# A change to a kernel

A Trainium2 kernel in Tile. Each change is traced through the code before it is run; then its result is given, and at the end why.

## The inputs

From the reference program:

~~~python
kernel_name = 'mk_gnn_ffn_d1_gnn_r8_42f988'
_drawn_inputs = setup_inputs
def setup_inputs(seed: int=0):
    np.random.seed(seed)
    _w = jnp.asarray
    def _rec_inputs():
        import jax
        import jax.numpy as jnp
        _gk = jax.random.key(seed)
        x = -0.0006008 + 1.001 * jax.random.normal(jax.random.fold_in(_gk, 1), (6250, 256), jnp.float32)
        src = jax.random.randint(jax.random.fold_in(_gk, 2), (100000,), 0, 6250, jnp.int32)
        dst = jax.random.randint(jax.random.fold_in(_gk, 3), (100000,), 0, 6250, jnp.int32)
        _o = jnp.argsort(dst, stable=True)
        src = src[_o]
        dst = dst[_o]
        return (x, src, dst)
    x, src, dst = _rec_inputs()
    def _L0_gnn_setup():
        import jax, jax.numpy as jnp
        import numpy as np
        N_NODES = 1250
        key = jax.random.key(seed)
        k1, k2, k3, k4 = jax.random.split(key, 4)
        h = jax.random.normal(k1, (N_NODES, 256), dtype=jnp.float32)
        edge_index = jax.random.randint(k2, (2, 40000), 0, N_NODES, dtype=jnp.int64)
        W = jax.random.normal(k3, (256, 512), dtype=jnp.float32) * (1.0 / np.sqrt(512.0))
        b = jax.random.normal(k4, (256,), dtype=jnp.float32) * 0.01
        return {'h': h, 'edge_index': edge_index, 'W': W, 'b': b}
    _L0_gnn_all = _L0_gnn_setup()
    _L0_gnn_in = {k: v for k, v in _L0_gnn_all.items() if k in ('W', 'b')}
    del _L0_gnn_all
    def _L0_ffn_setup():
        import jax, jax.numpy as jnp
        import numpy as np
        E = 8
        K = 2
        D = 256
        H = 512
        DOUT = 256
        EPS = 1e-05
        key = jax.random.key(seed)
        ks = jax.random.split(key, 9)
        s = 0.02
        return {'x': jax.random.normal(ks[0], (4, 1024, D), jnp.float32), 'gamma': 1.0 + 0.05 * jax.random.normal(ks[1], (D,), jnp.float32), 'beta': 0.05 * jax.random.normal(ks[2], (D,), jnp.float32), 'Wr': 0.01 * jax.random.normal(ks[3], (D, E), jnp.float32), 'br': jnp.zeros((E,), jnp.float32), 'W1': s * jax.random.normal(ks[4], (E, D, H), jnp.float32), 'b1': s * jax.random.normal(ks[5], (E, H), jnp.float32), 'W2': s * jax.random.normal(ks[6], (E, H, DOUT), jnp.float32), 'b2': s * jax.random.normal(ks[7], (E, DOUT), jnp.float32)}
    _L0_ffn_all = _L0_ffn_setup()
    _L0_ffn_in = {k: v for k, v in _L0_ffn_all.items() if k in ('gamma', 'beta', 'Wr', 'br', 'W1', 'b1', 'W2', 'b2')}
    del _L0_ffn_all
    return {'x': x, 'src': src, 'dst': dst, 'L0_gnn_W': _L0_gnn_in['W'], 'L0_gnn_b': _L0_gnn_in['b'], 'L0_ffn_gamma': _L0_ffn_in['gamma'], 'L0_ffn_beta': _L0_ffn_in['beta'], 'L0_ffn_Wr': _L0_ffn_in['Wr'], 'L0_ffn_br': _L0_ffn_in['br'], 'L0_ffn_W1': _L0_ffn_in['W1'], 'L0_ffn_b1': _L0_ffn_in['b1'], 'L0_ffn_W2': _L0_ffn_in['W2'], 'L0_ffn_b2': _L0_ffn_in['b2']}
def setup_inputs(seed=0):
    import zlib
    import numpy as np
    out = dict(_drawn_inputs(seed))
    spreads = {'L0_ffn_br': (0.0, 0.1)}
    factors = {'L0_gnn_b': 7.441,
     'L0_ffn_gamma': 7.443,
     'L0_ffn_beta': 6.444,
     'L0_ffn_b1': 8.0,
     'L0_ffn_b2': 5.237}
    for name, (base, spread) in spreads.items():
        noise = np.random.default_rng([zlib.crc32(name.encode()), seed]).standard_normal(out[name].shape)
        drawn = base * np.exp(spread * noise) if base else spread * noise
        out[name] = jnp.asarray(drawn.astype(out[name].dtype))
    for name, factor in factors.items():
        out[name] = (out[name] * factor).astype(out[name].dtype)
    return out
~~~

## The kernel

This version passes the check below. Parts that the changes do not touch are left out, as marked.

~~~python
from contextlib import ExitStack
import concourse.bass as bass
import concourse.tile as tile
from concourse import mybir
from concourse.masks import make_identity
from concourse._compat import with_exitstack
F32 = mybir.dt.float32
I32 = mybir.dt.int32
AF = mybir.ActivationFunctionType
ALU = mybir.AluOpType
AX = mybir.AxisListType
PSUM = bass.MemoryType.PSUM
DRAM = bass.MemoryType.DRAM
ET = mybir.EngineType
P = 128
EPS = 1e-5
C = 14
TB = 4
UB = 2
TG = 4
CW = 8
CAP = 64
XT = 3
GB = 3
XG = 16
@with_exitstack
def gnn_ffn_kernel(ctx: ExitStack, tc: tile.TileContext, x, x_cols, src, dst, gw_t, gb, gamma, beta,
                   wr, br, w1, b1, w2, b2, out):
    nc = tc.nc
    N, D = x.shape
    E = src.shape[0]
    NX, H = w1.shape[0], w1.shape[2]
    KD, KH = D // P, H // P
    NT = -(-N // P)
    TAIL = N - (NT - 1) * P
    EW = C * P
    W = -(-E // EW)
    WF = E // EW
    ER = E - WF * EW
    DA = D + 1
    HR = NT * P
    sizes = [TG] + [CW] * ((W - 4 * TG) // CW) + [TG] * 3
    assert sum(sizes) == W
    chunks = [(sum(sizes[:i]), n) for i, n in enumerate(sizes)]
    def share(nw):
        return P * nw // TG
    def more_at(nw):
        return NX * share(nw) + CAP
    def slot_number(nw):
        return more_at(nw) + XT * P
    SC = slot_number(CW) + CAP
    const = ctx.enter_context(tc.tile_pool(name="const", bufs=1))
    small = ctx.enter_context(tc.tile_pool(name="small", bufs=3))
    ps = ctx.enter_context(tc.tile_pool(name="ps", bufs=2, space=PSUM))
    dram = ctx.enter_context(tc.tile_pool(name="dram", bufs=1, space=DRAM))
    z_d = dram.tile([HR, D], F32, name="z_d")
    u_d = dram.tile([HR, D], F32, name="u_d")
    sums_d = [dram.tile([P, DA], F32, name=f"sums_d{i}") for i in range(2)]
    y_d = [dram.tile([slot_number(nw), D], F32, name=f"y_d{i}") for i, (_, nw) in enumerate(chunks)]
    AR = -(-(N + EW) // P)
    x1_d = dram.tile([W * P, D], F32, name="x1_d")
    acc_d = dram.tile([AR * P, DA], F32, name="acc_d")
    ident = const.tile([P, P], F32, name="ident")
    make_identity(nc, ident)
    ones = const.tile([P, P], F32, name="ones")
    nc.vector.memset(ones, 1.0)
    before = const.tile([P, NX, NX], F32, name="before")
    cols = ps.tile([P, 2 * P], F32, name="cols", bufs=1)
    lane = const.tile([P, 1], F32, name="lane")
    col = cols[:, :P]
    upper = const.tile([P, P], F32, name="upper")
    fast_pools = ctx.enter_context(ExitStack())
    edges = fast_pools.enter_context(tc.tile_pool(name="edges", bufs=1))
    rstd_x = edges.tile([P, NT], F32, name="rstd_x")
    u_pools = fast_pools.enter_context(ExitStack())
    u_pool = u_pools.enter_context(tc.tile_pool(name="u", bufs=2))
    x_t = u_pool.tile([P, NT, KD, P], F32, name="x_t", bufs=1)
    gc = u_pool.tile([P, 2 * KD, D], F32, name="gc", bufs=1)
    early_pools = ctx.enter_context(ExitStack())
    early = early_pools.enter_context(tc.tile_pool(name="early", bufs=2, side="right"))
    gw_sb = early.tile([P, 2 * KD, D], F32, name="gw_sb", bufs=1)
# ... lines 82 to 86 left out
    ej = early.tile([P, NX, NX], I32, name="ej", bufs=1)
    nc.gpsimd.iota(ej, pattern=[[-1, NX], [1, NX]], base=0, channel_multiplier=0)
    coli = early.tile([P, 2 * P], I32, name="coli", bufs=1)
    nc.gpsimd.iota(coli, pattern=[[1, 2 * P]], base=0, channel_multiplier=0)
    lanei = early.tile([P, 1], I32, name="lanei", bufs=1)
    nc.gpsimd.iota(lanei, pattern=[[1, 1]], base=0, channel_multiplier=1)
    def constants():
        nc.vector.tensor_scalar(before, ej, 0.0, None, op0=ALU.is_lt)
        nc.vector.tensor_copy(cols, coli)
        nc.vector.tensor_copy(lane, lanei)
        nc.vector.tensor_scalar(upper, col, lane, None, op0=ALU.is_gt)
    def root(a, n, width):
        r = small.tile([P, width], F32, name="root")
        nc.scalar.activation(r[:, :n], a[:, :n], AF.Sqrt)
        return r
    def rsqrt(y, a, r, n, width):
        nc.vector.reciprocal(y[:, :n], r[:, :n])
        t = small.tile([P, width], F32, name="newton")
        nc.vector.tensor_mul(t[:, :n], y[:, :n], y[:, :n])
        nc.vector.tensor_mul(t[:, :n], t[:, :n], a[:, :n])
        nc.vector.tensor_scalar(t[:, :n], t[:, :n], -0.5, 1.5, op0=ALU.mult, op1=ALU.add)
        nc.vector.tensor_mul(y[:, :n], y[:, :n], t[:, :n])
    def statistics(mv, t):
        st = small.tile([P, 6], F32, name="st")
        nc.vector.bn_stats(st, t)
        nc.vector.bn_aggr(mv, st)
    class Group:
        pass
    def load_x(pool, name, t0, n, width, bufs):
        full = n - 1 if t0 + n == NT and TAIL < P else n
        xt = pool.tile([P, width, D], F32, name=name, bufs=bufs)
        if full < n:
            nc.vector.memset(xt[:, full, :], 0.0)
            nc.sync.dma_start(xt[:TAIL, full, :], x[(t0 + full) * P:N, :])
        step = 1 if t0 == 0 and width == TB else TB
        for i in range(0, full, step):
            m = min(step, full - i)
            nc.sync.dma_start(xt[:, i:i + m, :],
                              x[(t0 + i) * P:(t0 + i + m) * P, :].rearrange("(t p) d -> p t d", p=P))
        return xt
    def rows_of(d, t0, n):
        return d[t0 * P:(t0 + n) * P, :].rearrange("(t p) d -> p t d", p=P)
    def center_weights(h):
        pc = ps.tile([P, D], F32, name="pm")
        for k in range(KD):
            nc.tensor.matmul(pc, ones, gw_sb[:, h * KD + k, :], start=(k == 0), stop=(k == KD - 1))
        for k in range(KD):
            nc.vector.scalar_tensor_tensor(gc[:, h * KD + k, :], pc, -1.0 / D, gw_sb[:, h * KD + k, :],
                                           op0=ALU.mult, op1=ALU.add)
    def product(t0, n, k0):
        pz = ps.tile([P, 2, D], F32, name="ph")
        for i in range(n):
            for k in range(KD):
                nc.tensor.matmul(pz[:, i, :], x_t[:, t0 + i, k, :], gc[:, k0 + k, :],
                                 start=(k == 0), stop=(k == KD - 1))
        return pz
    def z_statistics(t0, some):
        n = min(TB, NT - t0)
        if 0 in some:
            mvs[t0] = small.tile([P, TB, 2], F32, name="mv")
        for i in some:
            if i < n:
                statistics(mvs[t0][:, i, :], xts[t0][:, i, :])
    def z_deviations(t0):
        n = min(TB, NT - t0)
        a = small.tile([P, TB], F32, name="var_eps")
        nc.vector.tensor_scalar(a[:, :n], mvs[t0][:, :n, 1], EPS, None, op0=ALU.add)
        rsqrt(rstd_x[:, t0:t0 + n], a, root(a, n, TB), n, TB)
    def z_block(t0, between):
        n = min(TB, NT - t0)
        after = t0 + TB
        zt = early.tile([P, TB, D], F32, name="zt", bufs=3)
        for i in range(0, n, 2):
            m = min(2, n - i)
            pz = product(t0 + i, m, KD)
            for j in range(m):
                t = t0 + i + j
                nc.scalar.activation(zt[:, i + j, :], pz[:, j, :], AF.Identity, scale=rstd_x[:, t:t + 1])
            if i + m == n or t0 >= blocks[-3]:
                i0 = i if t0 >= blocks[-3] else 0
                nc.sync.dma_start(rows_of(z_d, t0 + i0, i + m - i0), zt[:, i0:i + m, :])
            if after in blocks:
                z_statistics(after, range(i, i + 2))
            if between:
                between.pop(0)()
        if after in blocks:
            z_deviations(after)
    src_i = const.tile([P, W, C], I32, name="src_i")
    dst_i = const.tile([P, W, C], I32, name="dst_i")
    wrong = const.tile([P, 6], F32, name="wrong")
    def load_edges():
        parts = []
        for idx, name in ((dst, "dst_r"), (src, "src_r")):
            r = early.tile([W, EW], I32, name=name, bufs=1)
            if ER:
                if idx is dst:
                    nc.gpsimd.iota(r, pattern=[[1, EW]], base=N, channel_multiplier=0)
                else:
                    nc.gpsimd.memset(r, 0)
                nc.sync.dma_start(r[WF:, :ER], idx[WF * EW:E].rearrange("(g j) -> g j", g=1))
            nc.sync.dma_start(r[:WF, :], idx[:WF * EW].rearrange("(g j) -> g j", g=WF))
            parts.append(r)
        follow = early.tile([W, 1], I32, name="follow", bufs=1)
        nc.vector.memset(follow, N + EW)
        nc.sync.dma_start(follow[:W - 1, :], bass.AP(tensor=dst.tensor, offset=dst.offset + EW,
                                                       ap=[[EW, W - 1], [1, 1]]))
        return parts, follow
    def place_edges(parts, follow):
        HC = C // 2
        fs = []
        for r, name in zip(parts, ("dst_f", "src_f")):
            f = early.tile([W, EW], F32, name=name, bufs=1)
            nc.gpsimd.tensor_copy(f, r)
            fs.append(f)
        def turn_edges(f, to, c0):
            pt = ps.tile([P, HC, W], F32, name="pm")
            for c in range(HC):
                nc.tensor.transpose(pt[:, c, :], f[:, (c0 + c) * P:(c0 + c + 1) * P], ident[:W, :W])
            nc.vector.tensor_copy(to.rearrange("p g c -> p c g")[:, c0:c0 + HC, :], pt)
        QE = EW // 4
        down = early.tile([W, QE], F32, name="down", bufs=1)
        def compare(i):
            at, n = i * QE, QE if i < 3 else QE - 1
            if i == 0:
                nc.vector.memset(wrong, 0.0)
            nc.vector.tensor_tensor(down[:, :n], fs[0][:, at + 1:at + 1 + n], fs[0][:, at:at + n], op=ALU.is_lt)
            if n < QE:
                nc.vector.tensor_tensor(down[:, n:], follow, fs[0][:, EW - 1:], op=ALU.is_lt)
            nc.vector.reduce_sum(wrong[:W, i:i + 1], down, axis=AX.X)
        return [lambda f=f, to=to, c0=c0: turn_edges(f, to, c0)
                for f, to in ((fs[1], src_i), (fs[0], dst_i)) for c0 in range(0, C, HC)], [lambda i=i: compare(i) for i in range(4)]
    start_i = edges.tile([1, W], I32, name="start_i")
    span_i = edges.tile([1, W], I32, name="span_i")
    bases = edges.tile([P, 2, W + 1], F32, name="bases")
    token = edges.tile([P, W], F32, name="token")
    tail_i = edges.tile([P, 2], I32, name="tail_i")
    wrongs = const.tile([1, 1], F32, name="wrongs")
    def place_windows():
        rows = early.tile([1, 2, W + 1], F32, name="rows", bufs=1)
        nc.vector.tensor_copy(rows[:, 0, :W], base_i)
        nc.vector.memset(rows[:, 0, 0:1], 0.0)
        nc.vector.memset(rows[:, 0, W:], float(N))
        nc.vector.memset(rows[:, 1, W:], 0.0)
        nc.vector.tensor_tensor(rows[:, 1, :W], rows[:, 0, 1:], rows[:, 0, :W], op=ALU.subtract)
        furthest = early.tile([1, W], F32, name="furthest", bufs=1)
        nc.vector.tensor_scalar(furthest, cols[0:1, :W], float(P - 1), float(N - P), op0=ALU.mult, op1=ALU.min)
        nc.vector.tensor_tensor(start_i, rows[:, 0, :W], furthest, op=ALU.min)
        nc.vector.tensor_scalar(span_i, rows[:, 1, :W], 0.0, float(P - 1), op0=ALU.max, op1=ALU.min)
        pb = ps.tile([P, 2, W + 1], F32, name="py", bufs=1)
        nc.tensor.matmul(pb, ones[0:1, :], rows, start=True, stop=True)
        nc.vector.tensor_copy(bases, pb)
    def place_rows():
        nc.vector.tensor_scalar(token, bases[:, 1, :W], lane, None, op0=ALU.is_gt)
        tail_f = early.tile([P, 2], F32, name="tail_f", bufs=1)
        nc.vector.tensor_tensor(tail_f[:, 0:1], bases[:, 0, W - 1:W], lane, op=ALU.add)
        nc.vector.tensor_scalar(tail_f[:, 1:2], tail_f[:, 0:1], float(N - 1), None, op0=ALU.min)
        nc.vector.tensor_copy(tail_i, tail_f)
    def check_windows():
        wide = early.tile([P, W], F32, name="wide", bufs=1)
        nc.vector.tensor_scalar(wide[:, :W - 1], bases[:, 1, :W - 1], float(P - 1), None, op0=ALU.is_gt)
        nc.vector.tensor_scalar(wide[:, W - 1:], bases[:, 1, W - 1:W], float(P), None, op0=ALU.is_gt)
        nc.vector.reduce_sum(wrong[:, 4:5], wide, axis=AX.X)
        nc.vector.tensor_scalar(wrong[:, 5:6], bases[:, 0, W - 2:W - 1], float(N - P), None, op0=ALU.is_gt)
    def sum_wrongs():
        pw = ps.tile([1, 6], F32, name="py", bufs=1)
        nc.tensor.matmul(pw, ones[:, 0:1], wrong, start=True, stop=True)
        nc.vector.reduce_sum(wrongs, pw, axis=AX.X)
    def u_stages():
        def load(B):
            B.x = load_x(u_pool, "xu", B.first, B.n, UB, 4)
        def one(B):
            B.ut = u_pool.tile([P, UB, D], F32, name="u_t", bufs=3)
            nc.vector.tensor_tensor(B.ut[:, :B.n, :], B.x[:, :B.n, :],
                                    gb_sb[:, None, :].to_broadcast([P, B.n, D]), op=ALU.add)
        def two(B):
            pu = product(B.first, B.n, 0)
            for i in range(B.n):
                t = B.first + i
                nc.vector.scalar_tensor_tensor(B.ut[:, i, :], pu[:, i, :], rstd_x[:, t:t + 1], B.ut[:, i, :],
                                               op0=ALU.mult, op1=ALU.add)
        def put(B):
            nc.sync.dma_start(rows_of(u_d, B.first, B.n), B.ut[:, :B.n, :])
        pairs = []
        for t0 in range(0, NT, UB):
            B = Group()
            B.first, B.n = t0, min(UB, NT - t0)
            pairs.append(B)
        for B in pairs[:3]:
            load(B)
        def step(t):
            if t + 3 < len(pairs):
                load(pairs[t + 3])
            if t < len(pairs):
                one(pairs[t])
                two(pairs[t])
            if t > 0:
                put(pairs[t - 1])
        return [lambda t=t: step(t) for t in range(len(pairs) + 1)]
    blocks = list(range(0, NT, TB))
    mvs, xts = {}, {}
    def load_block(t0):
        n = min(TB, NT - t0)
        xts[t0] = load_x(early, "xt", t0, n, TB, 6)
        nc.sync.dma_start(x_t[:, t0:t0 + n], x_cols[:, t0:t0 + n])
    base_i = early.tile([1, W], I32, name="base_i", bufs=1)
    for t0 in blocks[:4]:
        load_block(t0)
    edge_parts = load_edges()
    gb_sb = u_pool.tile([P, D], F32, name="gb_sb", bufs=1)
    nc.sync.dma_start(gb_sb, bass.AP(tensor=gb.tensor, offset=gb.offset, ap=[[0, P], [1, D]]))
    nc.sync.dma_start(base_i, bass.AP(tensor=dst.tensor, offset=dst.offset, ap=[[0, 1], [EW, W]]))
    steps, checks = place_edges(*edge_parts)
    steps = [constants, lambda: center_weights(0)] + steps + [place_windows, place_rows, *checks, check_windows, sum_wrongs]
    center_weights(1)
    z_statistics(0, range(TB))
    z_deviations(0)
    for t0 in blocks:
        if t0 + 4 * TB in blocks:
            load_block(t0 + 4 * TB)
        elif t0 == blocks[-3]:
            u_tasks = u_stages()
        z_block(t0, steps if t0 >= blocks[3] else None)
    assert not steps
    zero = u_pool.tile([CAP, D], F32, name="zero", bufs=1)
    nc.vector.memset(zero, 0.0)
    early_pools.close()
    br_sb = const.tile([P, NX], F32, name="br_sb")
    gamma_sb = const.tile([P, KD], F32, name="gamma_sb")
    beta_sb = const.tile([P, KD], F32, name="beta_sb")
    wr_sb = const.tile([P, KD, NX], F32, name="wr_sb")
    b1_sb = const.tile([P, NX, KH], F32, name="b1_sb")
    b2_sb = const.tile([P, NX, D], F32, name="b2_sb")
    def all_rows(row, dims):
        return bass.AP(tensor=row.tensor, offset=row.offset, ap=[[0, P], *dims])
    loads = [(br_sb, all_rows(br, [[1, NX]])), (gamma_sb, gamma),
             (beta_sb, beta), (wr_sb, wr.rearrange("(k p) e -> p k e", p=P)), (b1_sb, b1),
             (b2_sb, all_rows(b2, [[D, NX], [1, D]]))]
    loads += [(y_d[i][NX * share(nw):more_at(nw), :], zero) for i, (_, nw) in enumerate(chunks)]
    def weights(pool):
        w1_sb = pool.tile([P, NX, KD, H], F32, name="w1_sb", bufs=1)
        w2_sb = pool.tile([P, NX, KH, D], F32, name="w2_sb", bufs=1)
        parts = [(w1_sb[:, e], w1[e].rearrange("(k p) h -> p k h", p=P)) for e in range(NX)]
        parts += [(w2_sb[:, e], w2[e].rearrange("(k p) d -> p k d", p=P)) for e in range(NX)]
        return w1_sb, w2_sb, parts
    xg = [edges.tile([P, DA], F32, name=f"xg{i}") for i in range(XG)]
    for g in xg:
        nc.vector.memset(g[:, D:], 1.0)
    def variances(G):
        n = G.n
        G.a = small.tile([P, TG], F32, name="var_eps4")
        nc.vector.tensor_scalar(G.a[:, :n], G.mv[:, :n, 1], 1.0 + EPS, EPS * EPS, op0=ALU.mult, op1=ALU.add)
    def norms(G, work):
        n = G.n
        y = small.tile([P, TG], F32, name="rstd")
        rsqrt(y, G.a, G.root, n, TG)
        G.xn = []
        for i in range(n):
            xn = work.tile([P, D], F32, name="xn", bufs=min(n, TG))
            nc.vector.tensor_scalar(xn, G.x1[i], G.mv[:, i, 0:1], y[:, i:i + 1],
                                    op0=ALU.subtract, op1=ALU.mult)
            G.xn.append(xn)
        G.xn_t = work.tile([P, KD, TG, P], F32, name="xn_t", bufs=1)
    def roots(G):
        G.root = root(G.a, G.n, TG)
    def turn(G, k):
        pt = ps.tile([P, TG, P], F32, name="pm")
        for i in range(G.n):
            nc.tensor.transpose(pt[:, i, :], G.xn[i][:, k * P:(k + 1) * P], ident)
        nc.scalar.activation(G.xn_t[:, k, :G.n, :], pt[:, :G.n, :], AF.Identity,
                             bias=beta_sb[:, k:k + 1], scale=gamma_sb[:, k:k + 1])
    def route(G, work):
        n = G.n
        pl = ps.tile([P, TG, NX], F32, name="pm")
# ... lines 360 to 363 left out
        lg = small.tile([P, TG, NX], F32, name="lg", bufs=2)
        nc.vector.tensor_tensor(lg[:, :n], pl[:, :n], br_sb[:, None, :].to_broadcast([P, n, NX]),
                                op=ALU.add)
        top = small.tile([P, TG], F32, name="top")
        nc.vector.reduce_max(top[:, :n], lg[:, :n], axis=AX.X)
        less = small.tile([P, TG, NX], F32, name="less", bufs=2)
# ... lines 370 to 374 left out
        ahead = small.tile([P, TG, NX, NX], F32, name="ahead", bufs=1)
# ... lines 376 to 378 left out
        above = small.tile([P, TG, NX, NX], F32, name="above", bufs=1)
        nc.vector.tensor_tensor(above[:, :n], other, own, op=ALU.is_gt)
        nc.vector.tensor_add(above[:, :n], above[:, :n], ahead[:, :n])
        G.rank = work.tile([P, TG, NX], F32, name="rank", bufs=2)
        nc.vector.reduce_sum(G.rank[:, :n], above[:, :n], axis=AX.X)
    def exps(G):
        G.ex = small.tile([P, TG, NX], F32, name="ex", bufs=2)
        nc.scalar.activation(G.ex[:, :G.n], G.less[:, :G.n], AF.Exp)
    def weigh(G, work):
        n = G.n
        nc.vector.scalar_tensor_tensor(G.ex[:, :n], G.rank[:, :n], 2.0, G.ex[:, :n],
                                       op0=ALU.is_lt, op1=ALU.mult)
        total = small.tile([P, TG], F32, name="wsum")
        nc.vector.reduce_sum(total[:, :n], G.ex[:, :n], axis=AX.X)
        nc.vector.reciprocal(total[:, :n], total[:, :n])
        G.w = work.tile([P, TG, NX], F32, name="w", bufs=GB)
        nc.vector.tensor_tensor(G.w[:, :n], G.ex[:, :n], total[:, :n, None].to_broadcast([P, n, NX]),
                                op=ALU.mult)
    work = fast_pools.enter_context(tc.tile_pool(name="work", bufs=2, side="right"))
    HC = C // 2
    xs = work.tile([P, CW * KD * 2 * P + CAP], F32, name="xs", bufs=1)
    for n in {CW, sizes[0]}:
        nc.vector.memset(xs[:, n * KD * 2 * P:n * KD * 2 * P + CAP], 0.0)
    def window_rows(g):
        r = nc.values_load(start_i[0:1, g:g + 1], engines=(ET.SP,), min_val=0, max_val=N - P,
                           skip_runtime_bounds_check_because="clamped to it")
        return bass.ds(r, P)
    def gather(g, c):
        nc.gpsimd.indirect_dma_start(
            out=xg[(g * C + c) % XG][:, :D], out_offset=None, in_=z_d[:, :],
            in_offset=bass.IndirectOffsetOnAxis(ap=src_i[:, g, c:c + 1], axis=0))
    def hot_tiles(V, c):
        if c == 0:
            V.rel = small.tile([P, C], F32, name="rel")
            nc.vector.tensor_scalar(V.rel, dst_i[:, V.g, :], bases[:, 0, V.g:V.g + 1], None, op0=ALU.subtract)
        hot = work.tile([P, HC, P], F32, name="hot")
        V.hot.append(hot)
        nc.vector.tensor_tensor(hot, col[:, None, :].to_broadcast([P, HC, P]),
                                V.rel[:, c:c + HC, None].to_broadcast([P, HC, P]), op=ALU.is_equal)
    def add_edges(V, c):
        if c == 0:
            V.pS = ps.tile([P, DA], F32, name="pS")
        nc.tensor.matmul(V.pS, V.hot[c // HC][:, c % HC, :], xg[(V.g * C + c) % XG],
                         start=(c == 0), stop=(c == C - 1))
    def shared_row(V):
        if V.g > 0:
            nc.vector.tensor_tensor(V.pS[0:1, :], V.pS[0:1, :], V.before.row, op=ALU.add)
    def keep_sums(V):
        V.sums = work.tile([P, DA], F32, name="sums", bufs=1)
        nc.scalar.activation(V.sums, V.pS, AF.Copy)
    def put_sums(V):
        if V.g < W - 1:
            nc.sync.dma_start(sums_d[V.g % 2], V.sums)
    def share_row(V):
        if V.g < W - 1:
            r = nc.values_load(span_i[0:1, V.g:V.g + 1], engines=(ET.SP,), min_val=0, max_val=P - 1,
                               skip_runtime_bounds_check_because="clamped to it")
            V.row = work.tile([1, DA], F32, name="row", bufs=1)
            nc.sync.dma_start(V.row, sums_d[V.g % 2][bass.ds(r, 1), :])
    def load_u(V):
        V.x1 = work.tile([P, D], F32, name="x1", bufs=TG)
        if V.g < W - 1:
            nc.sync.dma_start(V.x1, u_d[window_rows(V.g), :])
        else:
            nc.gpsimd.indirect_dma_start(
                out=V.x1, out_offset=None, in_=u_d[:, :],
                in_offset=bass.IndirectOffsetOnAxis(ap=tail_i[:, 1:2], axis=0))
    def window_x1(V):
        rdeg = small.tile([P, 1], F32, name="rdeg")
        nc.vector.tensor_scalar(rdeg, V.pS[:, D:], 1.0, None, op0=ALU.max)
        nc.vector.reciprocal(rdeg, rdeg)
        nc.vector.scalar_tensor_tensor(V.x1, V.pS[:, :D], rdeg, V.x1, op0=ALU.mult, op1=ALU.add)
        nc.sync.dma_start(x1_d[V.g * P:(V.g + 1) * P, :], V.x1)
    def choices(G):
        n = G.n
        both = G.both = small.tile([P, 2, TG, NX], F32, name="both", bufs=2)
        nc.vector.scalar_tensor_tensor(both[:, 0], G.rank, 2.0,
                                       token[:, G.first:G.first + n, None].to_broadcast([P, n, NX]),
                                       op0=ALU.is_lt, op1=ALU.mult)
        less = small.tile([P, TG, NX, NX], F32, name="ahead", bufs=1)
        nc.vector.tensor_tensor(less, both[:, 0, :, None, :].to_broadcast([P, n, NX, NX]),
                                before[:, None, :, :].to_broadcast([P, n, NX, NX]), op=ALU.mult)
        nc.vector.reduce_sum(both[:, 1], less, axis=AX.X)
    def count_tokens(G, K, j0):
        n, both = G.n, G.both
        pc = ps.tile([P, 3, TG, NX], F32, name="pm")
# ... lines 465 to 467 left out
        place = work.tile([P, TG, NX], F32, name="place", bufs=GB)
        nc.vector.scalar_tensor_tensor(place, pc[:, 2], 1.0, both[:, 0], op0=ALU.add, op1=ALU.mult)
        G.place = place
        q = small.tile([P, TG, NX], F32, name="q", bufs=2)
        nc.vector.tensor_tensor(q, both[:, 0], pc[:, 1], op=ALU.mult)
        nc.vector.tensor_add(q, q, place)
        q2 = G.to = small.tile([P, 2, TG], F32, name="q2", bufs=2)
        for r in range(2):
            mine = small.tile([P, TG, NX], F32, name="mine", bufs=2)
# ... lines 477 to 479 left out
    def one_hot_slots(G, i):
        to = work.tile([P, 2 * P], F32, name="to", bufs=3)
        nc.vector.tensor_scalar(to, cols, G.to[:, 0, i:i + 1], None, op0=ALU.is_equal)
        nc.vector.scalar_tensor_tensor(to, cols, G.to[:, 1, i:i + 1], to, op0=ALU.is_equal, op1=ALU.add)
        G.one_hot[i] = to
    def sort_tokens(G, i, j):
        px = ps.tile([P, KD, 2 * P], F32, name="pm")
        for k in range(KD):
            nc.tensor.matmul(px[:, k, :], G.xn[i][:, k * P:(k + 1) * P], G.one_hot[i], start=True, stop=True)
        for k in range(KD):
            at = (j * KD + k) * 2 * P
            nc.scalar.activation(xs[:, at:at + 2 * P], px[:, k, :], AF.Identity,
                                 bias=beta_sb[:, k:k + 1], scale=gamma_sb[:, k:k + 1])
    def share_runs(K):
        nw = K.nw
        K.count_e = K.count[:, 0, :nw, :].rearrange("o j e -> o e j")
        runs = K.runs_f = small.tile([1, NX, CW, 2], F32, name="runs", bufs=2)
        for e0 in range(0, NX, NX // 2):
            some = slice(e0, e0 + NX // 2)
            part = small.tile([1, NX // 2, CW, CW], F32, name="above", bufs=1)
# ... lines 500 to 503 left out
        over = K.over = small.tile([1, NX, CW], F32, name="over", bufs=1)
        nc.vector.tensor_add(over[:, :, :nw], runs[:, :, :nw, 0], K.count_e)
        nc.vector.tensor_scalar(over[:, :, :nw], over[:, :, :nw], float(share(nw)), None, op0=ALU.is_gt)
        within = small.tile([1, NX, CW], F32, name="within", bufs=1)
        nc.vector.scalar_tensor_tensor(within[:, :, :nw], over[:, :, :nw], 0.0, K.count_e,
                                       op0=ALU.is_equal, op1=ALU.mult)
        K.kept = small.tile([1, NX], F32, name="kept", bufs=1)
        nc.vector.reduce_sum(K.kept, within[:, :, :nw], axis=AX.X)
    def place_runs(K):
        nw, runs = K.nw, K.runs_f
        rest = small.tile([1, NX], F32, name="rest", bufs=1)
        nc.vector.reduce_sum(rest, K.count_e, axis=AX.X)
        nc.vector.tensor_tensor(rest, rest, K.kept, op=ALU.subtract)
        tiles = K.tiles = small.tile([1, 2, NX], F32, name="tiles", bufs=1)
        more = small.tile([1, NX, CW], F32, name="within", bufs=1)
# ... lines 519 to 521 left out
        lower8 = small.tile([1, NX, NX], F32, name="lower8", bufs=1)
# ... lines 523 to 525 left out
        shift = small.tile([1, NX], F32, name="shift", bufs=1)
# ... lines 527 to 529 left out
        at = small.tile([1, NX, CW], F32, name="within", bufs=1)
# ... lines 531 to 537 left out
        K.runs = work.tile([1, NX, CW, 2], I32, name="runs_i")
        nc.vector.tensor_copy(K.runs[:, :, :nw, :], runs[:, :, :nw, :])
    def tile_experts(K):
        tiles = K.tiles
        cmp = small.tile([1, XT, NX], F32, name="cmp", bufs=1)
        end = small.tile([1, NX], F32, name="end", bufs=1)
# ... lines 544 to 546 left out
        of = small.tile([1, XT], F32, name="of", bufs=1)
        nc.vector.reduce_sum(of, cmp, axis=AX.X)
        K.expert = work.tile([1, XT], I32, name="expert_i")
        nc.vector.tensor_scalar(K.expert, of, float(NX - 1), None, op0=ALU.min)
        high = small.tile([1, 3], F32, name="high", bufs=1)
# ... lines 552 to 556 left out
    def find_rows(K):
        nw = K.nw
        pr = ps.tile([P, NX, CW], F32, name="pm")
        nc.tensor.matmul(pr[:, :, :nw], ones[0:1, :], K.runs_f[:, :, :nw, 0], start=True, stop=True)
        for i0, G in zip(range(0, nw, TG), K.groups):
            G.rows = work.tile([P, 2, TG], I32, name="rows_i", bufs=W // TG)
            G.w2 = work.tile([P, 2, TG], F32, name="w2", bufs=W // TG)
            row = small.tile([P, TG, NX], F32, name="q", bufs=2)
# ... lines 565 to 568 left out
            rows_f = small.tile([P, 2, TG], F32, name="rows_f", bufs=2)
            for r in range(2):
                for what, to in ((row, rows_f), (G.w, G.w2)):
                    mine = small.tile([P, TG, NX], F32, name="mine", bufs=2)
# ... lines 573 to 575 left out
    def copy_runs(K, e, j0, nw):
        if e == 0 and j0 == 0:
            assert K.index < 2 or Ks[K.index - 2].left == 0
            if K.index < 2:
                xe.append(slots.tile([P, KD, SC], F32, name=f"xe{K.index}", bufs=1))
# ... lines 581 to 593 left out
    def expert_stages(K):
        S, UE = share(K.nw), 2 * P // share(K.nw)
        def hidden(U, h):
            if h == 0:
                U.hid = slots.tile([P, KH, 2 * P], F32, name="hid")
            ph = ps.tile([P, KH // 2, 2 * P], F32, name="ph")
# ... lines 600 to 612 left out
        def result(U, h):
            if h == 0:
                U.py = ps.tile([P, 2, D], F32, name="py", bufs=1)
            for c in range(KH):
                nc.tensor.matmul(U.py[:, h, :], U.hid[:, c, h * P:(h + 1) * P], w2_sb[:, U.e + h * UE // 2, c, :],
                                 start=(c == 0), stop=(c == KH - 1))
            if h == 1:
                ys = slots.tile([P, 2, D], F32, name="rows", bufs=3)
                nc.vector.tensor_tensor(ys, U.py, b2_sb[:, U.e:U.e + UE, :].to_broadcast([P, 2, D]), op=ALU.add)
                nc.sync.dma_start(y_d[K.index][U.e * S:U.e * S + 2 * P, :].rearrange("(t p) d -> p t d", p=P), ys)
                K.left -= 1
        def one(T):
# ... lines 625 to 630 left out
            ph = ps.tile([P, H], F32, name="ph")
# ... lines 632 to 635 left out
            T.pre = slots.tile([P, H], F32, name="rows", bufs=3)
            nc.vector.tensor_copy(T.pre, ph)
        def two(T):
            pt = ps.tile([P, KH, P], F32, name="ph")
            for c in range(KH):
                nc.tensor.transpose(pt[:, c, :], T.pre[:, c * P:(c + 1) * P], ident)
            T.hid = slots.tile([P, KH, 2 * P], F32, name="hid")
            for c in range(KH):
                nc.scalar.activation(T.hid[:, c, :P], pt[:, c, :], AF.Gelu,
                                     bias=b1_sb[:, bass.ds(T.e, 1), c:c + 1].rearrange("p a c -> p (a c)"))
        def three(T):
            py = ps.tile([P, 2, D], F32, name="py", bufs=1)
            for c in range(KH):
                nc.tensor.matmul(py[:, 0, :], T.hid[:, c, :P],
                                 w2_sb[:, bass.ds(T.e, 1), c, :].rearrange("p a d -> p (a d)"),
                                 start=(c == 0), stop=(c == KH - 1))
            ys = slots.tile([P, 2, D], F32, name="rows", bufs=3)
            nc.vector.tensor_tensor(ys[:, 0, :], py[:, 0, :],
                                    b2_sb[:, bass.ds(T.e, 1), :].rearrange("p a d -> p (a d)"), op=ALU.add)
            at = more_at(K.nw) + T.first * P
            nc.sync.dma_start(y_d[K.index][at:at + P, :], ys[:, 0, :])
            K.left -= 1
        items = []
        for e in range(0, NX, UE):
            U = Group()
            U.e = e
            items.append([[(1.8 if UE == 1 else 2.0, lambda U=U, h=h: hidden(U, h)) for h in range(2)],
                          [(1.75, lambda U=U, h=h: result(U, h)) for h in range(2)]])
        for i in range(XT):
            T = Group()
            T.first = i
            items.append([[(1.7, lambda T=T: one(T))], [(0.5, lambda T=T: two(T))], [(1.75, lambda T=T: three(T))]])
        K.left = len(items)
        return [(us, f, K) for t in range(len(items) + 2) for d in range(3)
                if 0 <= t - d < len(items) and d < len(items[t - d]) for us, f in items[t - d][d]]
    def spare():
        nonlocal spares
        spares += 1
        return xg[(W * C + spares - 1) % XG][:, :D]
    def store(K, j, o):
        g = K.first + j
        if g < W - 1:
            nc.sync.dma_start(out[window_rows(g), :], o)
        else:
            nc.gpsimd.indirect_dma_start(
                out=out[:, :], out_offset=bass.IndirectOffsetOnAxis(ap=tail_i[:, 0:1], axis=0),
                in_=o, in_offset=None, bounds_check=N - 1, oob_is_err=False)
    def gather_rows(K, j, V):
        g = K.first + j
        gathered = now >= W * C - XG
        V.o = spare() if gathered else slots.tile([P, D], F32, name="o", bufs=1)
        nc.sync.dma_start(V.o, x1_d[g * P:(g + 1) * P, :])
        G, i = K.groups[j // TG], j % TG
        V.y2 = [spare() if gathered else slots.tile([P, D], F32, name="y2", bufs=2) for _ in range(2)]
        for r in range(2):
            nc.gpsimd.indirect_dma_start(
                out=V.y2[r], out_offset=None, in_=y_d[K.index][:, :],
                in_offset=bass.IndirectOffsetOnAxis(ap=G.rows[:, r, i:i + 1], axis=0))
    def add_rows(K, j, V):
        G, i = K.groups[j // TG], j % TG
        for r in range(2):
            nc.vector.scalar_tensor_tensor(V.o, V.y2[r], G.w2[:, r, i:i + 1], V.o, op0=ALU.mult, op1=ALU.add)
        store(K, j, V.o)
    hundreds = edges.tile([1, CW], F32, name="hundreds")
    nc.vector.tensor_scalar(hundreds, cols[0:1, :CW], float(P), None, op0=ALU.mult)
    tasks, later, xe, Ks, sums, adds = [], {}, [], [], [], []
    slots, w1_sb, w2_sb = None, None, None
    now, spent, rate, clock, due, spares = None, 0.0, 0.0, 0.0, 0.0, 0
    ends = [(first + n) * C - 1 for first, n in chunks]
    class Steps:
        def __init__(self, index):
            nw, short = chunks[index][1], index >= len(chunks) - 2
            if short:
                self.x1, self.var, self.roots, self.norms, self.turn = 2, 4, 5, 7, 10
                self.route, self.exps, self.weigh, self.choices, self.count = 13, 15, 16, 17, 19
                self.hot, self.sort, self.each, self.tiles, self.copied, self.pace = 22, 25, 1, 22, 28, 1
            else:
                self.x1, self.var, self.roots, self.norms, self.turn = 3, 6, 8, 11, 15
                self.route, self.exps, self.weigh, self.choices, self.count = 20, 22, 24, 25, 29
                self.hot, self.sort, self.each, self.tiles, self.copied, self.pace = 32, 36, 2, 34, 44, 1.5
            self.placed = self.copied + int(NX * nw // TG * self.pace) + 1
    steps_of = [Steps(i) for i in range(len(chunks))]
    def deadline(index):
        if index + 1 == len(chunks):
            return None
        t = ends[index + 1] + steps_of[index + 1].placed
        if chunks[index][1] > chunks[index + 1][1] or index == len(chunks) - 3:
            t = ends[index + 2] + steps_of[index + 2].copied - 4
        return t
    def at(t, f, *args):
        later.setdefault(max(t, now), []).append(lambda: f(*args))
    def window_done(V, G, K, t):
        i, j, S = V.g - G.first, V.g - K.first, steps_of[K.index]
        G.x1.append(V.x1)
        shared_row(V)
        at(t + 1, keep_sums, V)
        at(t + 4, put_sums, V)
        at(t + 8, share_row, V)
        at(t + S.x1, window_x1, V)
        at(t + S.x1, statistics, G.mv[:, i, :], V.x1)
        if i < TG - 1:
            return
        at(t + S.var, variances, G)
        at(t + S.roots, roots, G)
        at(t + S.norms, norms, G, work)
        for k in range(KD):
            at(t + S.turn + k, turn, G, k)
        at(t + S.route, route, G, work)
        at(t + S.exps, exps, G)
        at(t + S.weigh, weigh, G, work)
        at(t + S.choices, choices, G)
        at(t + S.count, count_tokens, G, K, j - i)
        G.one_hot = [None] * TG
        for m in range(TG):
            at(t + S.hot + S.each * m, one_hot_slots, G, m)
            at(t + S.sort + S.each * m, sort_tokens, G, m, j - i + m)
        if j == K.nw - 1:
            at(t + S.tiles, share_runs, K)
            at(t + S.tiles + S.each, place_runs, K)
            at(t + S.tiles + 2 * S.each, tile_experts, K)
            for n in range(NX * K.nw // TG):
                e, j0 = divmod(n * TG, K.nw)
                at(t + S.copied + int(n * S.pace), copy_runs, K, e, j0, TG)
            at(t + S.copied + 1, find_rows, K)
            at(t + S.placed, start_experts, K)
    def start_experts(K):
        nonlocal rate
        tasks.extend(expert_stages(K))
        Ks.append(K)
        rate, total = 0.0, 0.0
        for L in Ks:
            total += sum(us for us, _, of in tasks if of is L)
            if L.left and deadline(L.index):
                rate = max(rate, 1.01 * total / (deadline(L.index) - now))
        if K.index == len(chunks) - 1:
            rate = 2.0
        sums.extend((K, j) for j in range(K.nw))
    def sum_rows():
# ... lines 774 to 777 left out
        while sums and not sums[0][0].left and clock >= due and left < 100:
# ... lines 779 to 781 left out
            V = Group()
# ... lines 783 to 786 left out
            due = clock + 12.0 if left >= XG else max(due, clock - 6.0) + (4.0 if left > 0 else 2.4)
    def after(t):
        nonlocal now, spent, clock
        now = t
# ... lines 791 to 801 left out
    def new_window(g, V_before):
        V = Group()
        V.g, V.before, V.hot = g, V_before, []
        hot_tiles(V, 0)
        return V
    V = new_window(0, None)
# ... lines 808 to 812 left out
    for index, (first, nw) in enumerate(chunks):
        K = Group()
        K.index, K.first, K.nw, K.groups = index, first, nw, []
        K.count = work.tile([1, 2, CW, NX], F32, name="count")
        for g in range(first, first + nw):
            if g % TG == 0:
                G = Group()
                G.n, G.first, G.x1 = TG, g, []
                G.mv = small.tile([P, TG, 2], F32, name="mv4", bufs=2)
                K.groups.append(G)
            if g > 0:
                V = V_next
            for c in range(C):
# ... lines 826 to 836 left out
                if u_tasks and t % 2 == 0:
                    u_tasks.pop(0)()
                    if not u_tasks:
                        u_pools.close()
                        slots = fast_pools.enter_context(tc.tile_pool(name="slots", bufs=2))
# ... lines 842 to 854 left out
    wrong_i = const.tile([1, 1], I32, name="wrong_i")
# ... lines 856 to 859 left out
    with tc.If(wrong_r > 0), tc.tile_pool(name="gp", bufs=1) as gp:
        w1_sb, w2_sb, parts = weights(gp)
        for to, what in parts:
            nc.sync.dma_start(to, what)
        zeros = gp.tile([P, DA], F32, name="zeros")
# ... lines 865 to 867 left out
        lower = gp.tile([P, P], F32, name="lower")
        nc.vector.tensor_scalar(lower, col, lane, None, op0=ALU.is_lt)
        with tc.For_i(0, W * C) as j:
            idx = gp.tile([P, 2], I32, name="idx")
            for k, i in enumerate((src_i, dst_i)):
                nc.vector.tensor_copy(idx[:, k:k + 1], i.rearrange("p a b -> p (a b)")[:, bass.ds(j, 1)])
            ze = gp.tile([P, DA], F32, name="ze")
# ... lines 875 to 878 left out
            own = gp.tile([P, 1], F32, name="own")
            nc.vector.tensor_copy(own, idx[:, 1:2])
            pr = ps.tile([P, P], F32, name="pm")
            nc.tensor.transpose(pr, own.to_broadcast([P, P]), ident)
            same = gp.tile([P, P], F32, name="same")
            nc.vector.tensor_scalar(same, pr, own, None, op0=ALU.is_equal)
            earlier = gp.tile([P, P], F32, name="earlier")
            nc.vector.tensor_mul(earlier, same, lower)
            count = gp.tile([P, 1], F32, name="count")
            nc.vector.reduce_sum(count, earlier, axis=AX.X)
            spare = gp.tile([P, 1], F32, name="spare")
            nc.vector.scalar_tensor_tensor(spare, lane, float(N), own, op0=ALU.add, op1=ALU.subtract)
            nc.vector.scalar_tensor_tensor(spare, count, 0.0, spare, op0=ALU.is_gt, op1=ALU.mult)
            to = gp.tile([P, 1], I32, name="to")
            nc.vector.tensor_add(to, spare, own)
            pm = ps.tile([P, DA], F32, name="pS")
            nc.tensor.matmul(pm, same, ze, start=True, stop=True)
            merged = gp.tile([P, DA], F32, name="merged")
# ... lines 897 to 900 left out
        def node_tile(rows):
            G = Group()
            G.n = 1
            sums = gp.tile([P, DA], F32, name="sums")
            uw = gp.tile([P, D], F32, name="uw")
            nc.sync.dma_start(sums, acc_d[rows, :])
            nc.sync.dma_start(uw, u_d[rows, :])
            rdeg = gp.tile([P, 1], F32, name="rdeg")
            nc.vector.tensor_scalar(rdeg, sums[:, D:], 1.0, None, op0=ALU.max)
            nc.vector.reciprocal(rdeg, rdeg)
            acc = gp.tile([P, D], F32, name="acc")
            nc.vector.scalar_tensor_tensor(acc, sums[:, :D], rdeg, uw, op0=ALU.mult, op1=ALU.add)
            G.x1 = [acc]
            G.mv = gp.tile([P, 1, 2], F32, name="mv1")
# ... lines 915 to 923 left out
            for e in range(NX):
                hid = gp.tile([P, KH, P], F32, name="hid")
                for c in range(KH):
                    ph = ps.tile([P, P], F32, name="ph")
# ... lines 928 to 931 left out
                py = ps.tile([P, D], F32, name="py", bufs=1)
                for c in range(KH):
                    nc.tensor.matmul(py, hid[:, c, :], w2_sb[:, e, c, :], start=(c == 0), stop=(c == KH - 1))
                y = gp.tile([P, D], F32, name="y")
# ... lines 936 to 941 left out
def kernel(**inputs):
# ... lines 943 to 945 left out
    def columns(x):
        rows = np.concatenate([x, np.zeros((-len(x) % P, x.shape[1]), x.dtype)])
        return rows.reshape(-1, P, x.shape[1] // P, P).transpose(3, 0, 2, 1)
# ... lines 949 to 968 left out
    args = [nc.dram_tensor(k, v.shape, mybir.dt.from_np(v.dtype), kind="ExternalInput").ap()
            for k, v in arrays.items()]
    out = nc.dram_tensor("out_dram", a["x"].shape, F32, kind="ExternalOutput").ap()
# ... lines 972 to 976 left out
~~~

## The check

Each version is built for the chip and then run in the instruction-level simulator with its race detector on. The run must end, and the outputs must be finite and agree with the reference within bounds. A version can fail by a data race, a semaphore race, a deadlock, NaN or inf, wrong values, a read of memory that it has not written, or a refusal by the build. The simulator fills memory that was never written with NaN and refuses most reads of bytes that still belong to an earlier tile. Tile gives a tile its slot at its first write; tiles of one tag take their slots in the order in which the code first writes them, while other ready work may be reordered; a deadlock over slots is found when the kernel is built. The race detector takes semaphore waits and drains, with what follows from them, as order. Queue order serves between TensorE's matmuls and transposes, except in the row-tile case below; on another engine it does not order a compute instruction's write after an earlier compute instruction's read, whatever the distance. It also counts as data races, when nothing orders them, two engines on one PSUM bank and 32-partition quadrant, reads included; two matmuls from different row tiles of one tiling mode into one bank and quadrant; and two Pool instructions in which different Q7 cores both read or both write the same 16 partitions, the cores being counted from each operand's start partition. A wait on an engine's compute instruction covers its earlier compute instructions. Most reads of SBUF or PSUM bytes last written under another tensor's name are refused, padding included.

## Change 1, to the kernel above

~~~diff
--- before.py
+++ after.py
@@ -39,7 +39,7 @@
     ER = E - WF * EW
     DA = D + 1
     HR = NT * P
-    sizes = [TG] + [CW] * ((W - 4 * TG) // CW) + [TG] * 3
+    sizes = [CW] * ((W - 2 * TG) // CW) + [TG] * 2
     assert sum(sizes) == W
     chunks = [(sum(sizes[:i]), n) for i, n in enumerate(sizes)]
     def share(nw):
@@ -92,7 +92,7 @@
     nc.gpsimd.iota(lanei, pattern=[[1, 1]], base=0, channel_multiplier=1)
     def constants():
         nc.vector.tensor_scalar(before, ej, 0.0, None, op0=ALU.is_lt)
-        nc.vector.tensor_copy(cols, coli)
+        nc.scalar.activation(cols, coli, AF.Copy)
         nc.vector.tensor_copy(lane, lanei)
         nc.vector.tensor_scalar(upper, col, lane, None, op0=ALU.is_gt)
     def root(a, n, width):
@@ -140,21 +140,18 @@
                 nc.tensor.matmul(pz[:, i, :], x_t[:, t0 + i, k, :], gc[:, k0 + k, :],
                                  start=(k == 0), stop=(k == KD - 1))
         return pz
-    def z_statistics(t0, some):
-        n = min(TB, NT - t0)
-        if 0 in some:
-            mvs[t0] = small.tile([P, TB, 2], F32, name="mv")
+    def z_statistics(S, some):
+        if S.mv is None:
+            S.mv = small.tile([P, 2 * TB, 2], F32, name="mv", bufs=2)
         for i in some:
-            if i < n:
-                statistics(mvs[t0][:, i, :], xts[t0][:, i, :])
-    def z_deviations(t0):
-        n = min(TB, NT - t0)
-        a = small.tile([P, TB], F32, name="var_eps")
-        nc.vector.tensor_scalar(a[:, :n], mvs[t0][:, :n, 1], EPS, None, op0=ALU.add)
-        rsqrt(rstd_x[:, t0:t0 + n], a, root(a, n, TB), n, TB)
+            t = S.first + i
+            statistics(S.mv[:, i, :], xts[t - t % TB][:, t % TB, :])
+    def z_deviations(S):
+        a = small.tile([P, 2 * TB], F32, name="var_eps")
+        nc.vector.tensor_scalar(a[:, :S.n], S.mv[:, :S.n, 1], EPS, None, op0=ALU.add)
+        rsqrt(rstd_x[:, S.first:S.first + S.n], a, root(a, S.n, 2 * TB), S.n, 2 * TB)
     def z_block(t0, between):
         n = min(TB, NT - t0)
-        after = t0 + TB
         zt = early.tile([P, TB, D], F32, name="zt", bufs=3)
         for i in range(0, n, 2):
             m = min(2, n - i)
@@ -165,12 +162,10 @@
             if i + m == n or t0 >= blocks[-3]:
                 i0 = i if t0 >= blocks[-3] else 0
                 nc.sync.dma_start(rows_of(z_d, t0 + i0, i + m - i0), zt[:, i0:i + m, :])
-            if after in blocks:
-                z_statistics(after, range(i, i + 2))
+            for f in ahead[:2 if t0 == TB else 1]:
+                ahead.pop(0)()
             if between:
                 between.pop(0)()
-        if after in blocks:
-            z_deviations(after)
     src_i = const.tile([P, W, C], I32, name="src_i")
     dst_i = const.tile([P, W, C], I32, name="dst_i")
     wrong = const.tile([P, 6], F32, name="wrong")
@@ -202,19 +197,26 @@
             pt = ps.tile([P, HC, W], F32, name="pm")
             for c in range(HC):
                 nc.tensor.transpose(pt[:, c, :], f[:, (c0 + c) * P:(c0 + c + 1) * P], ident[:W, :W])
-            nc.vector.tensor_copy(to.rearrange("p g c -> p c g")[:, c0:c0 + HC, :], pt)
+            nc.scalar.activation(to.rearrange("p g c -> p c g")[:, c0:c0 + HC, :], pt, AF.Copy)
         QE = EW // 4
-        down = early.tile([W, QE], F32, name="down", bufs=1)
+        down4 = early.tile([W, 4, QE], F32, name="down", bufs=1)
         def compare(i):
-            at, n = i * QE, QE if i < 3 else QE - 1
+            at, n, down = i * QE, QE if i < 3 else QE - 1, down4[:, i, :]
+            nc.gpsimd.tensor_tensor(down[:, :n], fs[0][:, at:at + n], fs[0][:, at + 1:at + 1 + n], op=ALU.subtract)
+        def descents(i):
+            down = down4[:, i, :]
             if i == 0:
                 nc.vector.memset(wrong, 0.0)
-            nc.vector.tensor_tensor(down[:, :n], fs[0][:, at + 1:at + 1 + n], fs[0][:, at:at + n], op=ALU.is_lt)
-            if n < QE:
-                nc.vector.tensor_tensor(down[:, n:], follow, fs[0][:, EW - 1:], op=ALU.is_lt)
-            nc.vector.reduce_sum(wrong[:W, i:i + 1], down, axis=AX.X)
+            if i == 3:
+                nc.vector.tensor_tensor(down[:, QE - 1:], fs[0][:, EW - 1:], follow, op=ALU.subtract)
+            nc.vector.reduce_max(wrong[:W, i:i + 1], down, axis=AX.X)
+            if i == 3:
+                nc.vector.tensor_scalar(wrong[:W, :4], wrong[:W, :4], 0.0, None, op0=ALU.is_gt)
+        for i in range(4):
+            compare(i)
         return [lambda f=f, to=to, c0=c0: turn_edges(f, to, c0)
-                for f, to in ((fs[1], src_i), (fs[0], dst_i)) for c0 in range(0, C, HC)], [lambda i=i: compare(i) for i in range(4)]
+                for f, to in ((fs[1], src_i), (fs[0], dst_i)) for c0 in range(0, C, HC)], \
+               [lambda i=i: descents(i) for i in range(4)]
     start_i = edges.tile([1, W], I32, name="start_i")
     span_i = edges.tile([1, W], I32, name="span_i")
     bases = edges.tile([P, 2, W + 1], F32, name="bases")
@@ -232,6 +234,8 @@
         nc.vector.tensor_scalar(furthest, cols[0:1, :W], float(P - 1), float(N - P), op0=ALU.mult, op1=ALU.min)
         nc.vector.tensor_tensor(start_i, rows[:, 0, :W], furthest, op=ALU.min)
         nc.vector.tensor_scalar(span_i, rows[:, 1, :W], 0.0, float(P - 1), op0=ALU.max, op1=ALU.min)
+        return rows
+    def spread_windows(rows):
         pb = ps.tile([P, 2, W + 1], F32, name="py", bufs=1)
         nc.tensor.matmul(pb, ones[0:1, :], rows, start=True, stop=True)
         nc.vector.tensor_copy(bases, pb)
@@ -296,16 +300,31 @@
     nc.sync.dma_start(gb_sb, bass.AP(tensor=gb.tensor, offset=gb.offset, ap=[[0, P], [1, D]]))
     nc.sync.dma_start(base_i, bass.AP(tensor=dst.tensor, offset=dst.offset, ap=[[0, 1], [EW, W]]))
     steps, checks = place_edges(*edge_parts)
-    steps = [constants, lambda: center_weights(0)] + steps + [place_windows, place_rows, *checks, check_windows, sum_wrongs]
+    placed_rows = []
+    steps = [constants, lambda: center_weights(0), *steps, lambda: placed_rows.append(place_windows()), checks[0],
+             lambda: spread_windows(placed_rows[0]), checks[1], place_rows, checks[2], check_windows, checks[3],
+             lambda: None, sum_wrongs]
     center_weights(1)
-    z_statistics(0, range(TB))
-    z_deviations(0)
+    ahead, t0 = [], 0
+    while t0 < NT:
+        S = Group()
+        S.first, S.n, S.mv = t0, min(TB if t0 < 2 * TB else 2 * TB, NT - t0), None
+        pieces = [lambda S=S, i=i: z_statistics(S, range(i, min(i + 2, S.n))) for i in range(0, S.n, 2)]
+        last = pieces.pop()
+        pieces.append(lambda S=S, last=last: (last(), z_deviations(S)))
+        if t0 == 0:
+            for f in pieces:
+                f()
+        else:
+            ahead += pieces
+        t0 += S.n
     for t0 in blocks:
         if t0 + 4 * TB in blocks:
             load_block(t0 + 4 * TB)
         elif t0 == blocks[-3]:
             u_tasks = u_stages()
         z_block(t0, steps if t0 >= blocks[3] else None)
+    assert not ahead
     assert not steps
     zero = u_pool.tile([CAP, D], F32, name="zero", bufs=1)
     nc.vector.memset(zero, 0.0)
@@ -710,9 +729,9 @@
                 self.route, self.exps, self.weigh, self.choices, self.count = 13, 15, 16, 17, 19
                 self.hot, self.sort, self.each, self.tiles, self.copied, self.pace = 22, 25, 1, 22, 28, 1
             else:
-                self.x1, self.var, self.roots, self.norms, self.turn = 3, 6, 8, 11, 15
-                self.route, self.exps, self.weigh, self.choices, self.count = 20, 22, 24, 25, 29
-                self.hot, self.sort, self.each, self.tiles, self.copied, self.pace = 32, 36, 2, 34, 44, 1.5
+                self.x1, self.var, self.roots, self.norms, self.turn = 3, 5, 7, 9, 13
+                self.route, self.exps, self.weigh, self.choices, self.count = 17, 19, 21, 22, 25
+                self.hot, self.sort, self.each, self.tiles, self.copied, self.pace = 28, 31, 2, 29, 39, 1.5
             self.placed = self.copied + int(NX * nw // TG * self.pace) + 1
     steps_of = [Steps(i) for i in range(len(chunks))]
     def deadline(index):
~~~

### Trace

1. Hunks in order.
 - `sizes`: chunk list, so `chunks`, `y_d`, `ends`, `steps_of`, `loads`, and the `xs` memset set.
 - `constants`: ScalarE writes `cols` (PSUM) from int32 `coli`.
 - `z_statistics`/`z_deviations`: take a group S of up to 8 tiles; tags `mv` (now bufs=2), `var_eps`, `root`, `newton` are wider.
 - `z_block`: pops a list `ahead`.
 - `turn_edges`: ScalarE copies PSUM `pt` into int32 `src_i`/`dst_i`.
 - `compare`: Pool subtract into `down4`; `descents` reduces into `wrong`.
 - `place_windows` is split, with `spread_windows` using tag `py`.
 - `steps` is reordered and the `ahead` list is built.
 - `Steps`: earlier offsets for the long chunks.

2. Sizes. N=6250 gives NT=49, TAIL=106. E=100000 and EW=1792 give W=56, WF=55, ER=1440. New `sizes` = [8]*6+[4]*2 = 56, so `assert sum(sizes) == W` holds. There are 8 chunks, and ends are 111, 223, 335, 447, 559, 671, 727, 783.

3. Does the `xs` memset still cover the overrun? The set is now {8}, which zeroes columns 4096..4159. Chunk 0 has nw=8, so its overrun beyond window 7 is those columns. Chunks 6 and 7 have nw=4 and overrun at 2048..2111, which `sort_tokens` filled for window 4 of chunk 5. Those values are finite and of the same tile. The body of `copy_runs` is partly left out.

4. `assert K.index < 2 or Ks[K.index - 2].left == 0`. Long chunks now have copied=39 and placed=39+24+1=64; short ones have 28 and 28+8+1=37.
 - Chunk 0 starts experts at 175 with deadline 223+64=287; chunk 2 copies at 335+39=374.
 - Chunk 4 has deadline 671+64=735; chunk 6 copies at 727+28=755.
 - Chunk 5 starts at 735. `deadline(5)` is 783+28-4=807, and chunk 7 copies at 811. Work is 8*7.1+3*3.95=68.65, so the rate is 1.01*68.65/72=0.96.
 - At 764 chunk 6 adds 41.85 with deadline 820. The rate becomes about 1.01*82.6/56=1.49, and chunk 5 leaves near 792.

 `after` is partly left out, but the printed rates meet every deadline with room. Tag `expert_i` (two slots) is rewritten for chunk 7 at 783+24=807, after chunk 5's use of it.

5. Is `slots` open before the first copy? `u_tasks` has 26 entries, the last popped at t=50 at the latest, so it opens by 50. The first copy is at 111+39=150.

6. New long offsets: x1 3, var 5, roots 7, norms 9, turn 13-14, route 17, exps 19, weigh 21, choices 22, count 25, hot 28/30/32/34, sort 31/33/35/37, share/place/tile 29/31/33, copies 39..61, find 40. Each producer precedes its reader. Tag `to` has three slots: the fourth tile is written at 34 and its predecessor was last read by sort 0 at 31. `xn` has four slots, read until 37; the next norms come at 56+7 or later. `w` and `place` with three slots: group 0 of a chunk is read by `find_rows` at +96 from its own end, and the third later group arrives beyond that. The next chunk's first sort is at least 25 past +56, so 81, against a last copy at 61: `xs` is not overwritten early in program order. `x1` readers move earlier, which shortens the hold on its slots.

7. Groups of statistics: firsts 0, 4, 8, 16, 24, 32, 40, 48 with n = 4, 4, 8, 8, 8, 8, 8, 1. The pieces in `ahead` number 2+5*4+1=23. Each lambda binds S, i and last by default arguments. Could `rstd_x` be read before it is written?
 - Block 0 uses group 0, done at once, and pops 2 (group 4).
 - Block 4 pops 2 twice, completing group 8.
 - Blocks 8 and 12 complete group 16. Likewise blocks 32 and 36 complete group 40.
 - Block 40 pops the single piece of group 48, read by block 48.

 `for f in ahead[:...]` walks a copied slice, so popping inside is sound. `assert not ahead` holds.

8. Are the `xts` tiles present and still held? Block 4 reads xts[8] and xts[12], preloaded. Block 16 reads xts[24], loaded at iteration 8. Block 40 reads xts[48], loaded at iteration 32; it has full=0, is memset and then filled with 106 rows, so its padding is zero. Slots: block index b is loaded in iteration b-4 and replaces b-6, whose statistics were traced by iteration b-8 or up front. No cycle forms over six slots.

9. Widths: `a`, `root` and `newton` use width 8 and only columns :S.n, all written. `root` and `newton` share tags with width-4 tiles; a tag is sized to its maximum. Two `mv` slots serve groups finished in sequence.

10. `nc.scalar.activation(cols, coli, AF.Copy)`: the output is a 4-byte dtype in PSUM, which the Trainium skill's PSUM page permits for ScalarE. `cols` fills its own bank (pm 2, ph 2, py 1, pS 2, cols 1 = 8). VectorE's reads of `cols` are reads of the tile just written, so they receive a wait. Values 0..255 are exact in fp32. Integer to fp32 on this engine is a dtype conversion; no printed rule forbids it.

11. `turn_edges`: `pt` is 7*56*4=1568 bytes, one bank, fully written by seven transposes. ScalarE reads it in the vector copy's place and writes int32 to SBUF through step-14 columns. Node ids, and padding up to 8041, are whole numbers below 2^24, so rounding cannot alter them. The next `pm` writer in this tile's slot waits on this reader through the tile's release.

12. `compare` on Pool: both inputs and the output are SBUF, starting at partition 0 with 56 partitions, so each Q7 core keeps its own 16. `fs[0]` comes from `nc.gpsimd.tensor_copy`, traced earlier, and every start partition agrees. For i=3, at=1344 and n=447, reading up to column 1791. Column 447 of `down4[:, 3]` is written by `descents(3)` before its `reduce_max`. For i=2 the second operand ends at column 1344, in range.

13. Does the flag keep its meaning? dst[j]-dst[j+1] > 0 is a descent; the maximum per quarter is compared with 0 at i==3. Row 55 pads ascending N+1440..N+1791, and follow is N+1792, so the last difference is -1. Sorted data gives 0 in all four columns. The memset of `wrong` in checks[0] precedes `check_windows`, and checks[3] normalizes only `[:W, :4]` before `sum_wrongs`. Negative maxima therefore never reach the sum.

14. `steps` has 16 entries. Pops start at block 12: nine blocks of two plus one, 19 in all, so `assert not steps` holds. `rows` is returned by entry 7 and read by entry 9; `bases` is written by 9 and read by 11 and 13; `cols` and `lane` are written by 1.

15. Space: `down` grows by 5376 bytes in `early`. Early sums to about 79 KB, and const, small, edges and u to about 112 KB. That is roughly 191 KB against about 212,800 bytes, about 20 KB spare even with a few unseen small tiles.

16. Weighing. No printed line yields an unordered access, an early read, a slot cycle or a changed value. The riskiest new access is the read of `rstd_x` in `z_block`, closed by the double pop at `t0 == TB`. What remains is the int32 conversion on ScalarE and the unseen bodies of `after` and `copy_runs`. The forecast is that the version passes.

Verdict before the run: it passes the check (chance of passing: 88 in 100).

### Result

The version passed the check.

## Why change 1 passed

A near version read memory that it had not written, or went out of bounds:

~~~text
RuntimeError: Attempt to read data for sbuf tensor rstd_x_94 (id: 11) accessed memory that's uninitialized
~~~

From that version to this one:

~~~diff
--- before.py
+++ after.py
@@ -163,5 +163,5 @@
                 i0 = i if t0 >= blocks[-3] else 0
                 nc.sync.dma_start(rows_of(z_d, t0 + i0, i + m - i0), zt[:, i0:i + m, :])
-            if ahead:
+            for f in ahead[:2 if t0 == TB else 1]:
                 ahead.pop(0)()
             if between:
@@ -216,5 +216,6 @@
             compare(i)
         return [lambda f=f, to=to, c0=c0: turn_edges(f, to, c0)
-                for f, to in ((fs[1], src_i), (fs[0], dst_i)) for c0 in range(0, C, HC)], [lambda i=i: descents(i) for i in range(4)]
+                for f, to in ((fs[1], src_i), (fs[0], dst_i)) for c0 in range(0, C, HC)], \
+               [lambda i=i: descents(i) for i in range(4)]
     start_i = edges.tile([1, W], I32, name="start_i")
     span_i = edges.tile([1, W], I32, name="span_i")
~~~

It holds because every column of `rstd_x` is written before `z_block` uses it as `scale=rstd_x[:, t:t + 1]`. The place that needs the extra pops is block 8. Its group has eight tiles, so `ahead` holds four pieces for it, and only the last calls `z_deviations(S)`. Block 0 pops the two pieces of group 4. Block 4 runs its loop twice and, through `ahead[:2 if t0 == TB else 1]`, pops four pieces, so columns 8 to 15 exist when block 8 begins.

The near version popped one piece per trip (`if ahead:`). Block 4 then ran two of the four, and block 8 scaled by column 8 before any write: "sbuf tensor rstd_x_94 ... accessed memory that's uninitialized". The message names the tensor; that the reader is block 8's activation is likely, from the count. The other difference only wraps a `return` line.

Later groups need no double pop. Blocks 8 and 12 pop four pieces for group 16, and so on up to group 40. Block 40's first pop finishes group 48, 23 pieces in all.

The deciding rule is the checker's refusal to read unwritten bytes, given by the message; the schedule comes from the code.

On a chip. No chip run of this version is shown, and a pass in the simulator leaves that open.

The trace in hindsight. The forecast was right, and step 7 decided it with the correct pop counts. Step 8 is false in part: "statistics were traced by iteration b-8 or up front". For xts[4] (b=7) and xts[8] (b=8) they are traced in iterations 0 and 1, which is b-7; the reload comes in iteration b-4, so the slots stay safe. The piece count of 23, the 19 pops against 16 `steps` entries, the deadlines 735, 807 and 820, the 1568-byte `pt` and the 5376-byte growth recount correctly. Steps 3 and 4 leaned on the left-out bodies of `copy_runs` and `after`. The result settles for the simulator that the build accepts ScalarE's int32 conversions and that the unseen pacing meets the `left == 0` assertion.

To carry over. When per-block work is regrouped into larger units spread through a queue, count the pops before each unit's first reader, especially at the first large group, where six pieces had to be popped in four trips. An emptiness assertion at the end does not show that each piece ran in time.
